# A change to a kernel

A Trainium2 kernel in raw Bass. Each change is traced through the code before it is run; then its result is given, and at the end why.

## The inputs

From the reference program:

~~~python
kernel_name = 'mk_conv_attn_hybrid_d4_conv_nchw512_r4_86b449'
~~~

The reference program's inputs, by name, type and shape:

~~~text
x: float32 [16, 128, 32, 32]
L0_conv_conv_w: float32 [128, 8, 3, 3]
L0_conv_bn1_gamma: float32 [128]
L0_conv_bn1_beta: float32 [128]
L0_conv_bn2_gamma: float32 [128]
L0_conv_bn2_beta: float32 [128]
L0_conv_prelu_a: float32 [128]
L1_conv_w_qkv: float32 [384, 128]
L1_conv_w_dw: float32 [384, 1, 5, 5]
L1_conv_w_pw: float32 [48, 8, 8]
L1_conv_w_proj: float32 [128, 256]
L1_conv_bn_gamma: float32 [128]
L1_conv_bn_beta: float32 [128]
L2_attn_wq_s: float32 [128, 128]
L2_attn_wk_s: float32 [128, 128]
L2_attn_wv_r: float32 [128, 32]
L2_attn_wq_r: float32 [128, 128]
L2_attn_wk_ret: float32 [16, 16]
L2_attn_w_out: float32 [128, 128]
L2_ffn_router_w: float32 [11, 128]
L2_ffn_W1: float32 [6, 128, 341]
L2_ffn_b1: float32 [6, 341]
L2_ffn_W2: float32 [6, 341, 128]
L2_ffn_b2: float32 [6, 128]
L3_attn_Wq: float32 [128, 4096]
L3_attn_bq: float32 [4096]
L3_attn_Wk: float32 [128, 1024]
L3_attn_bk: float32 [1024]
L3_attn_Wv: float32 [128, 1024]
L3_attn_bv: float32 [1024]
L3_attn_Wo: float32 [1024, 128]
L3_attn_bo: float32 [128]
L3_ffn_gate_w: float32 [1, 128, 8]
L3_ffn_experts: float32 [8, 128, 128]
~~~

## The kernel

This version passes the check below. Parts that the changes do not touch are left out, as marked.

~~~python
from contextlib import ExitStack
import concourse.bass as bass
from concourse import mybir
F32 = mybir.dt.float32
BF16 = mybir.dt.bfloat16
ALU = mybir.AluOpType
ACT = mybir.ActivationFunctionType
AX = mybir.AxisListType
C = 128
B = 16
HW = 32
N = HW * HW
T = B * N
CH = 512
# ... lines 15 to 17 left out
    def __init__(self, eng, sem, base=0):
        self.eng, self.sem, self.base, self.n = eng, sem, base, 0
# ... lines 20 to 23 left out
class Mem:
# ... lines 25 to 33 left out
    def sb(self, name, shape, dt=F32):
        return self.ctx.enter_context(self.nc.sbuf_tensor(f"{self.tag}_{name}", shape, dt))
    def ps(self, name, shape, dt=F32):
        return self.ctx.enter_context(self.nc.psum_tensor(f"{self.tag}_{name}", shape, dt))
    def sem(self, name):
        self.sems.append(self.nc.alloc_semaphore(f"{self.tag}_{name}"))
        return self.sems[-1]
# ... lines 41 to 44 left out
def block_mask(g, out, k):
    cols = out.shape[1]
    view = out.rearrange("p (b k) -> p b k", k=k)
# ... lines 48 to 54 left out
        s = m.sem("step")
# ... lines 56 to 73 left out
def phase_conv(nc, K, D, X):
    P = HW + 2
    TAPS = 9
    CIN = 8
    NW = CIN * TAPS
    with Mem(nc, "conv") as m:
        Y = m.sb("Y", [C, T])
# ... lines 81 to 92 left out
        acc = [m.ps(f"acc{u}", [C, CH]) for u in range(2)]
# ... lines 94 to 105 left out
        acc_ready, stat_done, acc_saved = m.sem("acc_ready"), m.sem("stat_done"), m.sem("acc_saved")
# ... lines 107 to 117 left out
        with nc.Block() as block:
# ... lines 119 to 169 left out
            def _(v):
# ... lines 171 to 228 left out
                with v.Fori(0, NCH // 2) as i:
                    for h in range(2):
                        v.wait_ge(acc_saved, 2 * i + h + 1 + 2)
                        v.bn_stats(stats[:, bass.ds(2 * i + h, 1), :],
                                   Y[:, bass.ds((2 * i + h) * CH, CH)]).then_inc(stat_done, 1)
# ... lines 234 to 260 left out
            def _(a):
# ... lines 262 to 265 left out
                a.sem_inc(acc_saved, 2)
                def signs(b, u):
                    a.activation(img[u][:, 1:HW + 1, 1:HW + 1],
                                 X[:, bass.ds(b * N, N)].rearrange("c (y x) -> c y x", x=HW), ACT.Sign,
                                 bias=sm[:, 9, bass.ds(b, 1)], scale=sm[:, 8, bass.ds(b, 1)]).then_inc(img_ready, 1)
                def save(b, h):
                    a.wait_ge(acc_ready, 2 * b + h + 1)
                    a.copy(Y[:, bass.ds(b * N + h * CH, CH)], acc[h][:, :]).then_inc(acc_saved, 1)
# ... lines 274 to 284 left out
                def affine(b):
                    yb = Y[:, bass.ds(b * N, N)]
                    a.activation(yb, yb, ACT.Identity, bias=sm[:, 10, bass.ds(b, 1)], scale=S2).then_inc(lin_ready, 1)
# ... lines 288 to 301 left out
                for b in (B - 2, B - 1):
                    a.wait_ge(res_ready, b - 1)
                    negative_part(b, b % 2)
# ... lines 305 to 316 stand in the diff
    import numpy as np
    w = w_dw.reshape(16, PARTS, HD, 5, 5).transpose(1, 0, 2, 3, 4).reshape(PARTS, 4, 32, 5, 5)
    w = w[1:]
    out = np.zeros((4, 32, 2, 4, NG), w.dtype)
    seen = set()
    for g, (gy, gx) in enumerate(PLACES):
        for t, (py, px) in enumerate(PATTERN):
            y, x = gy + py, gx + px
# ... lines 325 to 330 stand in the diff
    if not isinstance(value, int) or value > 0:
        eng.wait_ge(sem, value)
def over_batches(eng, batch):
    batch(0, 0, 0)
    batch(1, 1, 0)
    with eng.Fori(1, B // 2 - 1) as i:
        for u in range(2):
# ... lines 338 to 356 stand in the diff
        wqkv = m.sb("wqkv", [C, PARTS, C])
        wproj = m.sb("wproj", [C, 2, C])
        pwt = m.sb("pwt", [C, PARTS, 4, 32])
        dwt = m.sb("dwt", [C, 2, 4, NG])
        taps = m.sb("taps", [C, TAPS])
        wpq = m.sb("wpq", [C, C])
        dwq = m.sb("dwq", [C, N])
        mask32 = m.sb("mask32", [C, 32])
        wagg = m.sb("wagg", [C, 2, 4, NG, 32])
        densel = m.sb("densel", [C, 2, 32])
# ... lines 367 to 369 left out
        rep = m.sb("rep", [C, 2, 4, REP])
        agg = m.sb("agg", [C, 2, N])
        q_base = [m.sb(f"qb{u}", [C, N]) for u in range(2)]
        q_agg = m.sb("qa", [C, N])
        kT = m.sb("kT", [C, 9, C])
        vT = m.sb("vT", [C, 9, C + 2])
        num_w = [m.sb(f"nw{u}", [C, C]) for u in range(3)]
        den_w = [m.sb(f"dw{u}", [C, 32]) for u in range(3)]
        ksum = m.sb("ksum", [C, 1])
        rec = m.sb("rec", [C, CH])
        recs = [m.sb(f"recs{u}", [C, CH]) for u in range(2)]
# ... lines 381 to 392 stand in the diff
        acc_ready, acc_saved = m.sem("acc_ready"), m.sem("acc_saved")
        rep_in = {p: m.sem(f"rep_in{p}") for p in (1, 2)}
        tap_done = m.sem("tap_done")
        tp_ready, tp_saved = m.sem("tp_ready"), m.sem("tp_saved")
        vk_ready, vk_saved = m.sem("vk_ready"), m.sem("vk_saved")
        q_ready = m.sem("q_ready")
        den_ready, den_read, rec_ready = m.sem("den_ready"), m.sem("den_read"), m.sem("rec_ready")
        nb_ready, rb_ready, recs_ready, o_ready = (m.sem(x) for x in ("nb_ready", "rb_ready", "recs_ready", "o_ready"))
        y_mm, y_saved, y_stat = m.sem("y_mm"), m.sem("y_saved"), m.sem("y_stat")
        y_out = [m.sem("y_out0"), m.sem("y_out1")]
        def window(u, p, dy, dx, rows=HW):
            at = MARGIN + dy * SIDE + dx
            return pad[u][:, p, at:at + rows * SIDE].rearrange("c (y x) -> c y x", x=SIDE)[:, :, 0:HW]
        def interior(u, p, row, rows):
            return window(u, p, 2 + row, 2, rows)
# ... lines 408 to 412 left out
        def acc_aggregate(b, last):
            return 12 * b + (6 if last else 12)
        def tp_base(b):
            return 10 * b - 4 if not isinstance(b, int) or b else 0
        def tp_aggregate(b, last):
            return 10 * b + (6 if last else 12)
        def vk_base(b):
            return 2 * b - 1 if not isinstance(b, int) or b else 0
        def vk_aggregate(b, last):
            return 2 * b + (1 if last else 2)
        with nc.Block() as block:
            @block.sync
            def _(sp):
                sp.dma_start(wqkv[:, :, :], D["w_qkvT"]).then_inc(w_in, 16)
                sp.dma_start(wproj[:, :, :], D["w_projT"]).then_inc(w_in, 16)
# ... lines 428 to 430 left out
                def replicate(b, u):
                    for p in (1, 2):
                        sp.wait_ge(acc_saved, 12 * b + 2 * p if not isinstance(b, int) or b else 2 * p + 2)
                        for j in range(4):
                            for t in range(4):
                                sp.dma_start(rep[32 * t:32 * t + 32, p - 1, j, :],
                                             pad[u][32 * j:32 * j + 32, p, SHIFTS[t]:SHIFTS[t] + REP]).then_inc(rep_in[p], 16)
                over_batches(sp, lambda b, u, last: replicate(b, u))
            @block.gpsimd
            def _(g):
# ... lines 441 to 456 left out
                with g.Fori(0, B) as b:
                    for h in range(2):
                        g.wait_ge(y_saved, 2 * b + h + 1)
                        g.dma_start(D["proj"][:, bass.ds(b * N + h * CH, CH)], y[h][:, :]).then_inc(y_out[h], 16)
# ... lines 461 to 463 left out
            def _(pe):
                pe.wait_ge(w_in, 80)
                pe.wait_ge(wagg_ready, 1)
                pe.wait_ge(const_ready, 1)
                def project(b):
# ... lines 469 to 498 stand in the diff
                        c = step[2]
                        p, lo, hi = fills(9 if base else 8)[c]
                        n = tp_base(b) if base else tp_aggregate(b, last)
                        if c == 0:
                            pe.wait_ge(acc_saved, (acc_project(b) if base else acc_aggregate(b, last)) + 6)
# ... lines 504 to 508 left out
                        for r in range(lo, hi):
                            source = pad[u][:, p, ROW0 + r * C:ROW0 + (r + 1) * C] if base else agg[:, p - 1, r * C:(r + 1) * C]
                            done = pe.transpose(tp[c % 2][:, r - lo, :], source, K["ident"][:, :])
# ... lines 512 to 527 stand in the diff
                                at = 32 * (2 * h + z)
                                done = pe.matmul(dp[at:at + 32, :], w[:, :], q[:, h * CH:(h + 1) * CH], start=True, stop=True)
                        done.then_inc(den_ready, 1)
                    elif kind == "nr":
                        h = step[1]
                        pe.wait_ge(rec_ready, b + 1)
                        if h == 0:
                            pe.wait_ge(tp_saved, tp_aggregate(b, True) + 4 if last or isinstance(b, int) and b == B - 2
                                       else tp_base(b + 2) + 4)
# ... lines 537 to 539 left out
                        for z in range(2):
                            at = 32 * (2 * h + z)
                            done = pe.matmul(rb[z][:, :], spread[at:at + 32, :], rec[at:at + 32, :], start=True, stop=True)
                        done.then_inc(rb_ready, 1)
                        for z, (w, q) in enumerate(((num_w[u], q_base[u]), (num_w[2], q_agg))):
                            for r in range(4):
                                rows, out = slice(32 * r, 32 * r + 32), (r + z) % 4 * 32
                                done = pe.matmul(nb[z][out:out + 32, :], w[rows, rows], q[rows, h * CH:(h + 1) * CH],
                                                 start=True, stop=True)
                        done.then_inc(nb_ready, 1)
# ... lines 550 to 574 stand in the diff
                v.wait_ge(w_in, 80)
                step(v.reduce_sum(mask32[:, :], K["mask8"][:, :].rearrange("p (t c) -> p c t", t=4), AX.X))
                step(v.tensor_tensor(wpq[:, :], pwt[:, 0, :, :].rearrange("p j c -> p (j c)"), K["mask8"][:, :], ALU.mult))
# ... lines 578 to 580 left out
                for p in range(2):
                    step(v.tensor_tensor(wagg[:, p, :, :, :],
                                         pwt[:, p + 1, :, :].rearrange("p j (o c) -> p j o c", o=1).to_broadcast([C, 4, NG, 32]),
                                         dwt[:, p, :, :].rearrange("p j (g o) -> p j g o", o=1).to_broadcast([C, 4, NG, 32]),
                                         ALU.mult))
                v.sem_inc(wagg_ready, 1)
                step(v.memset(densel[:, :, :], 0.0))
                for s in range(2):
                    step(v.tensor_copy(densel[:, s, 16 * s:16 * s + 16], K["mask8"][:, 0:C:HD]))
                v.wait_ge(const_ready, 1)
                def work(step, b, u, last):
                    kind = step[0]
                    base = "base" in step
# ... lines 594 to 604 stand in the diff
                        v.wait_ge(den_read, b + 1)
                        v.reciprocal(rec[:, :], rec[:, :]).then_inc(rec_ready, 1)
                    elif kind == "nr":
                        h = step[1]
                        v.wait_ge(nb_ready, 2 * b + h + 1)
                        wait_if(v, y_mm, 2 * b + h)
                        for z in range(2):
                            v.wait_ge(recs_ready, 4 * b + 2 * h + z + 1)
                            v.tensor_tensor(o[z][:, :], nb[z][:, :], recs[z][:, :], ALU.mult).then_inc(o_ready, 1)
                def tap(b, u, t):
                    image = window(u, 0, *divmod(t, 5))
                    out = dwq[:, :].rearrange("c (y x) -> c y x", x=HW)
                    if t == 0:
                        wait_if(v, acc_ready, 12 * b + 6)
                        v.tensor_scalar(out, image, taps[:, 0:1], None, ALU.mult).then_inc(tap_done, 1)
                    else:
                        v.wait_ge(tap_done, TAPS * b + t)
                        v.scalar_tensor_tensor(out, image, taps[:, t:t + 1], out, ALU.mult, ALU.add).then_inc(tap_done, 1)
                def statistics(b):
                    for h in range(2):
                        v.wait_ge(y_saved, 2 * b + h + 1)
                        v.bn_stats(stats[:, bass.ds(2 * b + h, 1), :], y[h][:, :]).then_inc(y_stat, 1)
                for step in BASE_STEPS:
# ... lines 628 to 638 stand in the diff
                        statistics(b - 1)
                over_batches(v, batch)
                for step in OUTPUTS:
                    work(step, B - 1, 1, True)
                statistics(B - 1)
            @block.scalar
            def _(a):
                a.wait_ge(pad_zero, 2)
                def project(b, u):
                    n = acc_project(b)
                    for c in range(6):
                        p, h = divmod(c, 2)
                        if h == 0 and (not isinstance(b, int) or b >= 2):
                            if p == 0:
                                a.wait_ge(tap_done, TAPS * (b - 1))
                            else:
# ... lines 655 to 661 stand in the diff
                    cols = slice(h * CH, (h + 1) * CH)
                    if part == 2:
                        a.activation(q_agg[:, cols], acc[h][:, :], ACT.Relu).then_inc(acc_saved, 1)
# ... lines 665 to 671 stand in the diff
                        p, lo, hi = fills(9 if base else 8)[c]
                        n, k = (tp_base(b), vk_base(b)) if base else (tp_aggregate(b, last), vk_aggregate(b, last))
                        if c == 0:
                            wait_if(a, vk_ready, k)
                        a.wait_ge(tp_ready, n + c + 1)
                        if p == 1:
                            a.activation(kT[:, lo:hi, :], tp[c % 2][:, 0:hi - lo, :], ACT.Relu).then_inc(tp_saved, 1)
                        else:
                            a.copy(vT[:, lo:hi, 0:C], tp[c % 2][:, 0:hi - lo, :]).then_inc(tp_saved, 1)
                    elif step[0] == "nr":
                        h = step[1]
                        a.wait_ge(rb_ready, 2 * b + h + 1)
                        for z in range(2):
                            wait_if(a, o_ready, 4 * b + 2 * h + z - 1)
                            a.copy(recs[z][:, :], rb[z][:, :]).then_inc(recs_ready, 1)
                    elif step[0] == "y":
                        h = step[1]
# ... lines 689 to 695 stand in the diff
                def batch(b, u, last):
# ... lines 697 to 704 stand in the diff
                        chunk(b, c, last)
                over_batches(a, batch)
                for step in OUTPUTS:
                    work(step, B - 1, True)
def phase_linatt_norm(nc, K, D, X):
    with Mem(nc, "lan") as m:
        y = [m.sb(f"y{u}", [C, 2 * N]) for u in range(2)]
# ... lines 712 to 714 left out
        S, T0, V = (cv[:, i:i + 1] for i in range(3))
# ... lines 716 to 719 left out
        W = 2 * N
        NT = T // W
        with nc.Block() as block:
            @block.sync
            def _(sp):
                def load(k, u):
                    sp.dma_start(y[u][:, :], D["proj"][:, bass.ds(k * W, W)]).then_inc(y_in[u], 16)
# ... lines 727 to 763 left out
def over(eng, total, step, r=2, peel=1):
    for n in range(r * peel):
        step(n, n % r, False)
    with eng.Fori(peel, total // r - 1) as i:
        for u in range(r):
            step(r * i + u, u, False)
    for n in range(total - r, total):
        step(n, n % r, n == total - 1)
# ... lines 772 to 774 left out
    def __init__(self, m, K, X, r=2):
        self.K, self.X, self.r = K, X, r
# ... lines 777 to 844 left out
def phase_attn_prep(nc, K, D, X):
    R = 4
    with Mem(nc, "ap") as m:
# ... lines 848 to 853 left out
        part = [m.sb(f"part{w}", [C, 2, 3, CH], BF16) for w in range(R)]
# ... lines 855 to 865 left out
        with nc.Block() as block:
# ... lines 867 to 892 left out
                def step(n, w, last):
                    ln.gpsimd(g, n, w % 2)
                    if not isinstance(n, int) or n > 1:
                        lows(n - 2, (w - 2) % R)
# ... lines 897 to 900 left out
            def _(pe):
# ... lines 902 to 905 left out
                def step(n, u, last):
                    ln.tensor_back(pe, n, u)
                    if ahead(n):
                        ln.tensor_front(pe, n + 2, u)
                    pe.wait_ge(ln.saved, n + 1)
                    for z, w in enumerate((wq, wk)):
                        wait_if(pe, left1, 2 * n - 1 + z)
                        pe.matmul(pz[z][:, :], w[:, :], xc[u][:, :], start=True, stop=True).then_inc(z_ready, 1)
                    for h in range(2):
                        wait_if(pe, uv_saved, 2 * n - 1 + h)
                        for r in range(2):
                            k = 2 * h + r
                            done = pe.matmul(puv[h][:, r, :], xc[u][:, k * C:(k + 1) * C], wuv[:, :], start=True, stop=True)
                        done.then_inc(uv_ready, 1)
# ... lines 920 to 931 left out
                def step(n, w, last):
                    u = w % 2
                    wait_if(v, uv_ready, 2 * n - 2)
                    ln.vector_save(v, n, xc[u][:, :])
                    if not isinstance(n, int) or n > 0:
                        results(n - 1, (w - 1) % R)
                    if ahead(n):
                        ln.vector_stats(v, n + 2, u)
# ... lines 940 to 955 left out
                def step(n, w, last):
                    if not isinstance(n, int) or n > 0:
                        mids(n - 1, (w - 1) % R)
                    if not last:
                        ln.scalar(a, n + 1, (w + 1) % 2)
                    if ahead(n, 3):
                        ln.sync(a, n + 3, (w + 1) % 2)
                    for z in range(2):
                        a.wait_ge(z_ready, 2 * n + z + 1)
                        wait_if(a, z_out[w], 16 // R * (n - w))
                        a.activation(part[w][:, z, 0, :], pz[z][:, :], ACT.Copy, scale=SCALE if z == 0 else 1.0).then_inc(high, 1)
# ... lines 967 to 978 left out
SLOTS = 4
# ... lines 980 to 989 left out
def side_work(k, first, last):
    post = not first
    work = []
# ... lines 993 to 1012 left out
def phase_attn(nc, K, D, X):
# ... lines 1014 to 1018 left out
    with Mem(nc, "at") as m:
# ... lines 1020 to 1037 left out
        S = [m.ps(f"S{u}", [C, CH]) for u in range(RING)]
        num = m.ps("num", [C, CH])
        den = m.ps("den", [C, CH])
# ... lines 1041 to 1059 left out
        def side_at(b, what, last=False):
# ... lines 1061 to 1083 left out
        with nc.Block() as block:
            @block.sync
            def _(sp):
# ... lines 1087 to 1093 left out
                def rows(b, u, z):
# ... lines 1095 to 1132 left out
            def _(g):
# ... lines 1134 to 1140 left out
                def retrieve(b, h, part, tokens):
                    done = (0, 1, 4, 7, 7, 9, 10)[part]
# ... lines 1143 to 1231 left out
                def values(b, u, k):
                    g, j = divmod(k, 8)
                    if k == 0:
                        pe.wait_ge(rv_in[u], 8 * (b - u) + 16)
                    if j == 0:
                        wait_if(pe, num_saved, 4 * b + g)
                    pe.wait_ge(p_ready, HEADS * b + 4 * k + 4)
                    for i in range(QUAD):
                        last = pe.matmul(num[32 * i:32 * i + 32, :], rvt[u][:, j, :], P[k % SLOTS][:, i, :],
                                         start=(j == 0), stop=(j == 7))
                    last.then_inc(pv_done, 1)
# ... lines 1243 to 1391 left out
def phase_norm(nc, K, X, Y, tag, tokens=None):
    with Mem(nc, tag) as m:
        R = 4
# ... lines 1395 to 1405 left out
                def step(n, u, last):
                    if tokens is None:
                        ln.scalar(a, n, u)
                        return
                    wait_if(a, tok_out[u], 16 // R * (n - u))
                    ln.scalar(a, n, u)
                    a.wait_ge(ln.xt_ready, n + 1)
                    a.dma_start(tokens[bass.ds(n * CH, CH), :].rearrange("(r p) c -> p r c", p=C), ln.xt[u][:, :, :])\
                     .then_inc(tok_out[u], 16)
# ... lines 1415 to 1420 left out
                def step(n, u, last):
                    ln.tensor_back(pe, n, u)
                    if ahead(n, R):
                        ln.tensor_front(pe, n + R, u)
# ... lines 1425 to 1429 left out
                def step(n, u, last):
                    ln.vector_save(v, n, Y[:, bass.ds(n * CH, CH)])
                    if ahead(n, R):
                        ln.vector_stats(v, n + R, u)
# ... lines 1434 to 1439 left out
FT = 16
# ... lines 1441 to 1446 left out
        for j, part in enumerate(parts):
            w[i, j] = part / 6
    return w
def phase_router(nc, K, D, Y, wcol, b2w):
    with Mem(nc, "rt") as m:
# ... lines 1452 to 1465 left out
        px = m.ps("px", [C, FT, B])
# ... lines 1467 to 1471 left out
        NM, SUM, V1, V2, R1, S = (cv[:, i:i + 1] for i in range(6))
# ... lines 1473 to 1537 left out
def phase_ffn(nc, K, D, X, Y, wcol, b2w):
    R = 4
    LEAD = 2
    with Mem(nc, "ff") as m:
# ... lines 1542 to 1551 left out
        with nc.Block() as block:
# ... lines 1553 to 1558 left out
            def _(pe):
# ... lines 1560 to 1565 left out
                def batch(b, u, last):
                    pe.wait_ge(w2_ready, b + 1)
                    for j in range(ITEMS):
# ... lines 1569 to 1576 left out
                        done = pe.matmul(po[half][:, :], w2s[u][:, f, :], hs[j % R][:, :],
# ... lines 1578 to 1610 left out
def phase_gqa(nc, K, D, X, Y):
    GH = G8 * H4
    TL = N // C
    with Mem(nc, "gq") as m:
# ... lines 1615 to 1647 left out
        with nc.Block() as block:
# ... lines 1649 to 1654 left out
                def step(b, u, last):
                    wait_if(sp, s_mm, b - 1)
                    sp.dma_start(ys[u][:, :], Y[:, bass.ds(b * N, N)]).then_inc(y_in[u], 16)
                over(sp, B, step)
            @block.tensor
            def _(pe):
# ... lines 1661 to 1691 left out
                def step(b, u, last):
                    if not isinstance(b, int) or b + 2 < B:
                        scores(b + 2, u)
                    pe.wait_ge(a_ready, b + 1)
                    for h in range(2):
                        wait_if(pe, x_ready, 2 * b - 1 + h)
                        pe.matmul(po[h][:, :], A[u][:, :], Y[:, bass.ds(b * N + h * CH, CH)], start=True, stop=True).then_inc(o_mm, 1)
                    if not last:
                        sums(b + 1)
# ... lines 1701 to 1707 left out
            def _(v):
# ... lines 1709 to 1764 left out
                def step(b, u, last):
                    st = Chain(v, dstep, NW * b + FIRST)
                    if not last:
                        below_max(b + 1, st)
                    mixing(b, u, st)
                    if not last:
                        weights(b + 1, st)
                        assert st.n == NW
                    for h in range(2):
                        v.wait_ge(o_mm, 2 * b + h + 1)
                        xb = X[:, bass.ds(b * N + h * CH, CH)]
                        v.scalar_tensor_tensor(xb, po[h][:, :], bias[u][:, :], xb, ALU.add, ALU.add).then_inc(x_ready, 1)
                over(v, B, step)
E8 = 8
ITERS = 8
# ... lines 1780 to 1786 stand in the diff
        G = m.sb("G", [C, NT, E8])
        tmp = m.sb("tmp", [C, NT, E8])
        cg = m.sb("cg", [C, NT, E8])
        mask = m.sb("mask", [C, NT, E8], BF16)
        oneb = m.sb("oneb", [C, C], BF16)
        lower = m.sb("lower", [C, C], BF16)
        uu = m.sb("uu", [C, NT])
        ss = m.sb("ss", [C, NT])
        vv = m.sb("vv", [C, E8])
        part = m.sb("part", [C, E8])
# ... lines 1797 to 1805 left out
        before = m.sb("before", [C, E8, NT])
# ... lines 1807 to 1810 left out
        rows = m.sb("rows", [C, E8, 2, C])
        tile_of, base, rank, tok = (m.sb(x, [C, E8]) for x in ("tile_of", "base", "rank", "tok"))
# ... lines 1813 to 1835 left out
        with nc.Block() as block:
            @block.sync
            def _(sp):
                sp.wait_ge(const_ready, 1)
                for j in range(4):
# ... lines 1841 to 1847 stand in the diff
            def _(g):
                step = Chain(g, pool)
                step(g.memset(gw[:, :, :], 0.0))
# ... lines 1851 to 1861 left out
            def _(pe):
                pe.wait_ge(g_in, 64)
                pe.wait_ge(const_ready, 2)
                def step(n, u, last):
                    wait_if(pe, g_copied, n - 1)
                    for j in range(4):
                        done = pe.matmul(pp[u][:, :, :].rearrange("p t e -> p (t e)"), gw[:, j, :],
                                         Y[:, bass.ds((4 * n + j) * CH, CH)], start=(j == 0), stop=(j == 3))
                    done.then_inc(g_mm, 1)
                    if not isinstance(n, int) or n:
                        tokens(n - 1, 1 - u)
                def tokens(n, u):
                    pe.wait_ge(g_copied, n + 1)
                    wait_if(pe, g_saved, n - 1)
                    for k in range(4):
                        done = pe.transpose(pq[u][:, :, :].rearrange("p t e -> p (t e)")[:, k * C:(k + 1) * C],
                                            gT[u][:, k * C:(k + 1) * C], K["ident"][:, :])
                    done.then_inc(g_tp, 1)
                over(pe, NG4, step, 2, 2)
                tokens(NG4 - 1, 1)
                for i in range(ITERS):
                    pe.wait_ge(v_ready, i + 1)
                    pe.matmul(pr[:, :], K["ones"][:, :], part[:, :], start=True, stop=True).then_inc(pe_s, 1)
# ... lines 1885 to 1900 left out
                for e in range(E8):
                    h, at = e // 4, slice((e % 4) * C, (e % 4 + 1) * C)
# ... lines 1903 to 1911 left out
            def _(a):
                def step(n, u, last):
                    a.wait_ge(g_mm, n + 1)
                    wait_if(a, g_tp, n - 1)
                    a.copy(gT[u][:, :], pp[u][:, :, :].rearrange("p t e -> p (t e)")).then_inc(g_copied, 1)
                over(a, NG4, step)
            @block.vector
            def _(v):
# ... lines 1920 to 2001 left out
                for h in range(2):
                    four = slice(4 * h, 4 * h + 4)
                    for dst, bank in ((onehotT[:, four, :], pp), (rows[:, four, 0, :], pq), (rows[:, four, 1, :], pw)):
# ... lines 2005 to 2007 left out
                pair = [flat(found[k]).rearrange("p (e z n) -> p e z n", z=2, n=C) for k in range(4)]
                for k in range(4):
# ... lines 2010 to 2034 stand in the diff
            @block.gpsimd
            def _(g):
                for e in range(E8):
                    g.indirect_dma_start(got[:, e, :], None, D["tokens"], bass.IndirectOffsetOnAxis(ap=ids[:, e:e + 1], axis=0))\
                     .then_inc(got_in, 16)
                for e in range(E8):
# ... lines 2041 to 2057 stand in the diff
                    pe.wait_ge(got_in, 16 * E8)
                    wait_if(pe, t_saved, e - 1)
                    pe.transpose(pt[e % 2][:, :], got[:, e, :], K["ident"][:, :]).then_inc(t_ready, 1)
                pe.wait_ge(e_in, 16)
                for e in range(E8):
                    pe.wait_ge(t_saved, e + 1)
# ... lines 2064 to 2076 stand in the diff
                    v.wait_ge(t_ready, e + 1)
                    v.tensor_copy(gotT[:, e, :], pt[e % 2][:, :]).then_inc(t_saved, 1)
                for e in range(E8):
                    v.wait_ge(o_mm, e + 1)
                    v.tensor_scalar(give[:, e, :], po[e % 2][:, :], ws[:, e:e + 1], None, ALU.mult).then_inc(o_saved, 1)
                def step(b, u, last):
                    for h in range(2):
                        v.wait_ge(x_mm, 2 * b + h + 1)
                        xb = X[:, bass.ds(b * N + h * CH, CH)]
                        v.tensor_tensor(xb, xb, px[u][h][:, :, :].rearrange("p r c -> p (r c)"), ALU.add).then_inc(x_ready, 1)
                over(v, B, step)
            @block.scalar
            def _(a):
                def step(b, u, last):
                    a.wait_ge(x_ready, 2 * b + 2)
                    a.dma_start(D["out"][bass.ds(b, 1)].rearrange("o c n -> c (o n)"), X[:, bass.ds(b * N, N)]).then_inc(out[u], 16)
# ... lines 2093 to 2095 left out
def build(nc, D):
    with ExitStack() as ctx:
        def sb(name, shape, dt=F32):
            return ctx.enter_context(nc.sbuf_tensor(name, shape, dt))
        K = {"ident": sb("ident", [C, C]), "ones": sb("ones", [C, C]),
             "neghalf": sb("neghalf", [C, C]), "mask8": sb("mask8", [C, C]),
             "eps": sb("eps", [C, 4]), "negone": sb("negone", [C, 4]),
             "stats": sb("bnstats", [C, NCH, 6])}
        X = sb("X", [C, T])
# ... lines 2105 to 2107 left out
        D["res"] = nc.dram_tensor("res", [T, C], F32).ap()
# ... lines 2109 to 2115 left out
        with Mem(nc, "ffn") as m:
            Y = m.sb("Y", [C, T])
            wcol, b2w = m.sb("wcol", [C, FT, B]), m.sb("b2w", [C, B])
            phase_norm(nc, K, X, Y, "n2")
            phase_router(nc, K, D, Y, wcol, b2w)
            phase_ffn(nc, K, D, X, Y, wcol, b2w)
        with Mem(nc, "gqa") as m:
            Y = m.sb("Y", [C, T])
            phase_norm(nc, K, X, Y, "n3")
# ... lines 2125 to 2134 stand in the diff
    w = x["L0_conv_conv_w"]
    out = {"x": x["x"].reshape(B, C, N),
           "conv_w": w.reshape(C, 72),
# ... lines 2138 to 2142 left out
    out["w_projT"] = np.stack([w[:, 0], np.roll(w[:, 1], 32, axis=0)], axis=1)
# ... lines 2144 to 2176 left out
    arrays, D = {}, {}
    for name, a in data.items():
        arrays[f"in_{name}_dram"] = a
        D[name] = nc.dram_tensor(f"in_{name}_dram", a.shape, mybir.dt.from_np(a.dtype), kind="ExternalInput").ap()
# ... lines 2181 to 2184 left out
~~~

## The check

Each version is built for the chip and then run in the instruction-level simulator with its race detector on. The run must end, and the outputs must be finite and agree with the reference within bounds. A version can fail by a data race, a semaphore race, a deadlock, NaN or inf, wrong values, a read of memory that it has not written, or a refusal by the build. The simulator fills memory that was never written with NaN and refuses most reads of bytes that still belong to an earlier tile. The race detector takes semaphore waits and drains, with what follows from them, as order. Queue order serves between TensorE's matmuls and transposes, except in the row-tile case below; on another engine it does not order a compute instruction's write after an earlier compute instruction's read, whatever the distance. It also counts as data races, when nothing orders them, two engines on one PSUM bank and 32-partition quadrant, reads included; two matmuls from different row tiles of one tiling mode into one bank and quadrant; and two Pool instructions in which different Q7 cores both read or both write the same 16 partitions, the cores being counted from each operand's start partition. A wait on an engine's compute instruction covers its earlier compute instructions. Most reads of SBUF or PSUM bytes last written under another tensor's name are refused, padding included.

## Change 1, to the kernel above

~~~diff
--- before.py
+++ after.py
@@ -305,12 +305,16 @@
 HD = 8
 PARTS = 3
 SIDE = 36
-PATTERN = ((0, 0), (0, 1), (0, 3), (1, 3))
-PLACES = ((0, 1), (0, 0), (1, -1), (1, 1), (2, 0), (3, -1), (3, 1), (4, 0))
-NG = len(PLACES)
+PATTERN = ((0, 0), (0, 1), (0, 2), (0, 3))
+PLACES = tuple((y, 0) for y in range(5))
+SINGLES = tuple((y, 4) for y in range(5))
+NF = len(PLACES)
+NG = NF + len(SINGLES)
+SLOTS = 4 * NF + len(SINGLES)
+FIRST_SINGLE = 2 * NF
 SHIFTS = tuple(SIDE * y + x for y, x in PATTERN)
 MARGIN = 1
-REP = SIDE * SIDE + 2
+REP = SIDE * SIDE + 6
 PAD = MARGIN + REP + max(SHIFTS) + 2
 EPS_ATT = 1e-15
 def tap_weights(w_dw):
@@ -325,6 +329,9 @@
             if 0 <= y < 5 and 0 <= x < 5 and (y, x) not in seen:
                 seen.add((y, x))
                 out[t, :, :, :, g] = w[:, :, :, y, x].transpose(2, 0, 1)
+    for s, (y, x) in enumerate(SINGLES):
+        seen.add((y, x))
+        out[:, :, :, :, NF + s] = w[:, :, :, y, x].transpose(2, 0, 1)
     assert len(seen) == 25
     return out.reshape(C, 2, 4, NG)
 def wait_if(eng, sem, value):
@@ -338,19 +345,18 @@
             batch(2 * i + u, u, 0)
     batch(B - 2, 0, 0)
     batch(B - 1, 1, 1)
-SLOT = {0: [("tp", "agg", 0), ("tp", "agg", 1)], 2: [("tp", "agg", 2), ("tp", "agg", 3)], 5: [("vk", "agg")],
-        8: [("den",), ("tp", "base", 0), ("tp", "base", 1)], 10: [("tp", "base", 2), ("tp", "base", 3)],
-        14: [("nr", 0)], 18: [("y", 0), ("nr", 1)], 22: [("y", 1), ("tp", "base", 4), ("tp", "base", 5)],
-        26: [("vk", "base")]}
+SLOT = {0: [("tp", "agg", 0), ("tp", "agg", 1)], 2: [("tp", "agg", 2), ("tp", "agg", 3)], 4: [("vk", "agg")],
+        6: [("den",), ("tp", "base", 0), ("tp", "base", 1)], 8: [("tp", "base", 2), ("tp", "base", 3)],
+        12: [("nr", 0)], 17: [("y", 0), ("nr", 1)], 21: [("y", 1), ("tp", "base", 4), ("tp", "base", 5)],
+        23: [("vk", "base")]}
 BASE_STEPS = [s for g in sorted(SLOT) for s in SLOT[g] if "base" in s]
 OUTPUTS = [s for g in sorted(SLOT) for s in SLOT[g] if "base" not in s]
 TAPS = 25
-EARLY = 4
-BUSY = (5, 6, 8, 9, 10, 11, 14, 15, 18, 26, 27)
-TAP_AFTER = [g for g in range(4 * NG) if g not in BUSY]
-assert EARLY + len(TAP_AFTER) == TAPS
+TAPS_AT = {4: 12, 6: 1, 12: 5, 17: 6, 21: 1}
+DRAIN_AT = {FIRST_SINGLE + len(SINGLES) - 1: (0, 1), SLOTS - NF - 1: (2,), SLOTS - 1: (3,)}
+assert sum(TAPS_AT.values()) == TAPS
 def slot_work(first, last):
-    for g in range(4 * NG):
+    for g in range(SLOTS):
         yield g, [s for s in SLOT.get(g, ()) if not (last if "base" in s else first)]
 def phase_linatt(nc, K, D, X):
     with Mem(nc, "la") as m:
@@ -381,12 +387,12 @@
         o = [m.sb(f"o{u}", [C, CH]) for u in range(2)]
         y = [m.sb(f"y{u}", [C, CH]) for u in range(2)]
         stats = K["stats"]
-        acc = [m.ps(f"acc{u}", [C, CH]) for u in range(2)]
+        acc = [m.ps(f"acc{u}", [C, CH]) for u in range(4)]
         rb = [m.ps(f"rb{u}", [C, CH]) for u in range(2)]
         tp = [bank[:, :].rearrange("p (r c) -> p r c", c=C) for bank in rb]
-        vkp = m.ps("vkp", [C, CH])
         nb = [m.ps(f"nb{u}", [C, CH]) for u in range(2)]
-        dp = m.ps("dp", [C, CH])
+        vkp = {"agg": acc[3], "base": acc[1]}
+        dp, yp = acc[2], acc[0]
         w_in = m.sem("w_in")
         pool, vec = m.sem("pool"), m.sem("vec")
         const_ready, pad_zero, wagg_ready = m.sem("const_ready"), m.sem("pad_zero"), m.sem("wagg_ready")
@@ -469,30 +475,58 @@
                     n = acc_project(b)
                     for c in range(6):
                         p, h = divmod(c, 2)
-                        wait_if(pe, acc_saved, n + c - 1)
-                        pe.matmul(acc[h][:, :], wqkv[:, p, :], X[:, bass.ds(b * N + h * CH, CH)],
+                        wait_if(pe, acc_saved, n + c - 3)
+                        pe.matmul(acc[(c + 2) % 4][:, :], wqkv[:, p, :], X[:, bass.ds(b * N + h * CH, CH)],
                                   start=True, stop=True).then_inc(acc_ready, 1)
-                def group(b, n, i):
-                    c, g = divmod(i, NG)
+                def view(rows, p, h, j, gy, gx):
+                    at = MARGIN + (gy + 16 * h) * SIDE + gx
+                    return rep[rows, p - 1, j, at:at + 16 * SIDE].rearrange("c (y x) -> c y x", x=SIDE)[:, :, 0:HW]
+                def four_taps(b, n, c, g, last):
                     p, h = c // 2 + 1, c % 2
-                    if g == 0:
-                        pe.wait_ge(rep_in[p], 256 * b + 256)
-                        wait_if(pe, acc_saved, n + c - 1)
-                    gy, gx = PLACES[g]
-                    at = MARGIN + (gy + 16 * h) * SIDE + gx
+                    if g == 0 and c < 2:
+                        if h == 0:
+                            pe.wait_ge(rep_in[1], 256 * b + 256)
+                        wait_if(pe, acc_saved, n if last else n + c - 3)
+                    if g == NF - 1 and c == 1:
+                        pe.wait_ge(rep_in[2], 256 * b + 256)
+                        wait_if(pe, acc_saved, n)
+                        if not isinstance(b, int) or b:
+                            pe.wait_ge(den_read, b)
+                            pe.wait_ge(vk_saved, vk_aggregate(b - 1, False) + 1)
                     for j in range(4):
-                        view = rep[:, p - 1, j, at:at + 16 * SIDE].rearrange("c (y x) -> c y x", x=SIDE)
-                        last = pe.matmul(acc[h][32 * j:32 * j + 32, :], wagg[:, p - 1, j, g, :],
-                                         view[:, :, 0:HW], start=(g == 0), stop=(g == NG - 1))
-                    if g == NG - 1:
-                        last.then_inc(acc_ready, 1)
-                def queries(b, n):
+                        done = pe.matmul(acc[c][32 * j:32 * j + 32, :], wagg[:, p - 1, j, g, :],
+                                         view(slice(0, C), p, h, j, *PLACES[g]),
+                                         start=(c < 2 and g == 0), stop=(c >= 2 and g == NF - 1))
+                    if c >= 2 and g == NF - 1:
+                        done.then_inc(acc_ready, 1)
+                def one_tap(s):
+                    y, x = SINGLES[s]
+                    for c in (2, 3, 0, 1):
+                        p, h = c // 2 + 1, c % 2
+                        rows = slice(32 * c, 32 * c + 32)
+                        for j in range(4):
+                            done = pe.matmul(acc[c][32 * j:32 * j + 32, :], wagg[rows, p - 1, j, NF + s, :],
+                                             view(rows, p, h, j, y - PATTERN[c][0], x - PATTERN[c][1]),
+                                             start=(c >= 2 and s == 0), stop=(c < 2 and s == len(SINGLES) - 1))
+                        if c < 2 and s == len(SINGLES) - 1:
+                            done.then_inc(acc_ready, 1)
+                def taps_at(b, n, i, last):
+                    if i < FIRST_SINGLE:
+                        four_taps(b, n, *divmod(i, NF), last)
+                    elif i < FIRST_SINGLE + len(SINGLES):
+                        one_tap(i - FIRST_SINGLE)
+                    else:
+                        four_taps(b, n, *divmod(i - len(SINGLES), NF), last)
+                def queries(b, n, last):
                     pe.wait_ge(tap_done, TAPS * b + TAPS)
+                    wait_if(pe, y_saved, 2 * b)
                     for h in range(2):
-                        wait_if(pe, acc_saved, n + 4 + h - 1)
+                        pe.wait_ge(acc_saved, n + 1 + h)
+                        if h == 1 and not last:
+                            pe.wait_ge(vk_saved, vk_base(b + 1) + 1)
                         pe.matmul(acc[h][:, :], wpq[:, :], dwq[:, h * CH:(h + 1) * CH], start=True, stop=True)\
                           .then_inc(acc_ready, 1)
-                def work(step, b, u, last):
+                def work(step, b, u, last, n_acc):
                     kind = step[0]
                     base = "base" in step
                     if kind == "tp":
@@ -512,16 +546,16 @@
                         done.then_inc(tp_ready, 1)
                     elif kind == "vk":
                         tiles = 9 if base else 8
-                        n, k = (tp_base(b), vk_base(b)) if base else (tp_aggregate(b, last), vk_aggregate(b, last))
+                        n = tp_base(b) if base else tp_aggregate(b, last)
+                        pe.wait_ge(acc_saved, n_acc + 2 if base else n_acc)
                         pe.wait_ge(tp_saved, n + len(fills(tiles)))
-                        wait_if(pe, vk_saved, k)
                         for r in range(tiles):
-                            done = pe.matmul(vkp[:, 0:C + 1], kT[:, r, :], vT[:, r, 0:C + 1],
+                            done = pe.matmul(vkp[step[1]][:, 0:C + 1], kT[:, r, :], vT[:, r, 0:C + 1],
                                              start=(r == 0), stop=(r == tiles - 1))
                         done.then_inc(vk_ready, 1)
                     elif kind == "den":
                         pe.wait_ge(vk_saved, vk_aggregate(b, last) + 1)
-                        wait_if(pe, y_saved, 2 * b)
+                        pe.wait_ge(acc_saved, n_acc)
                         pe.wait_ge(q_ready, b + 1)
                         for h in range(2):
                             for z, (w, q) in enumerate(((den_w[u], q_base[u]), (den_w[2], q_agg))):
@@ -550,25 +584,26 @@
                     else:
                         h = step[1]
                         pe.wait_ge(o_ready, 4 * b + 2 * h + 2)
+                        pe.wait_ge(acc_saved, n_acc + 1)
                         if h == 1:
                             pe.wait_ge(y_saved, 2 * b + 1)
-                        pe.matmul(dp[:, :], wproj[:, 0, :], o[0][:, :], start=True, stop=False)
-                        pe.matmul(dp[:, :], wproj[:, 1, :], o[1][:, :], start=False, stop=True).then_inc(y_mm, 1)
+                        pe.matmul(yp[:, :], wproj[:, 0, :], o[0][:, :], start=True, stop=False)
+                        pe.matmul(yp[:, :], wproj[:, 1, :], o[1][:, :], start=False, stop=True).then_inc(y_mm, 1)
                 project(0)
                 for step in BASE_STEPS:
-                    work(step, 0, 0, False)
+                    work(step, 0, 0, False, 4)
                 def batch(b, u, last):
                     if not last:
                         project(b + 1)
                     n = acc_aggregate(b, last)
                     for i, steps in slot_work(isinstance(b, int) and b == 0, last):
-                        group(b, n, i)
+                        taps_at(b, n, i, last)
                         for step in steps:
-                            work(step, b + 1 if "base" in step else b - 1, 1 - u, False)
-                    queries(b, n)
+                            work(step, b + 1 if "base" in step else b - 1, 1 - u, False, n)
+                    queries(b, n, last)
                 over_batches(pe, batch)
                 for step in OUTPUTS:
-                    work(step, B - 1, 1, True)
+                    work(step, B - 1, 1, True, acc_aggregate(B - 1, True) + 4)
             @block.vector
             def _(v):
                 step = Chain(v, vec)
@@ -594,11 +629,12 @@
                     if kind == "vk":
                         w, s = (u, 0) if base else (2, 1)
                         v.wait_ge(vk_ready, (vk_base(b) if base else vk_aggregate(b, last)) + 1)
+                        v.tensor_tensor(num_w[w][:, :], vkp[step[1]][:, 0:C], K["mask8"][:, :], ALU.mult)
+                        v.tensor_scalar(den_w[w][:, :], densel[:, s, :], vkp[step[1]][:, C:C + 1], None, ALU.mult)\
+                         .then_inc(vk_saved, 1)
                         if base:
                             v.tensor_scalar(q_base[u][:, :].rearrange("c (y x) -> c y x", x=HW), interior(u, 0, 0, HW),
                                             0.0, None, ALU.max).then_inc(q_ready, 1)
-                        v.tensor_tensor(num_w[w][:, :], vkp[:, 0:C], K["mask8"][:, :], ALU.mult)
-                        v.tensor_scalar(den_w[w][:, :], densel[:, s, :], vkp[:, C:C + 1], None, ALU.mult).then_inc(vk_saved, 1)
                     elif kind == "den":
                         v.wait_ge(den_ready, b + 1)
                         v.tensor_scalar(rec[:, :], dp[:, :], EPS_ATT, None, ALU.add).then_inc(den_read, 1)
@@ -628,11 +664,11 @@
                     work(step, 0, 0, False)
                 def batch(b, u, last):
                     first = isinstance(b, int) and b == 0
-                    for t in range(EARLY):
-                        tap(b, u, t)
+                    t = 0
                     for i, steps in slot_work(first, last):
-                        if i in TAP_AFTER:
-                            tap(b, u, EARLY + TAP_AFTER.index(i))
+                        for t in range(t, t + TAPS_AT.get(i, 0)):
+                            tap(b, u, t)
+                        t += i in TAPS_AT
                         for step in steps:
                             work(step, b + 1 if "base" in step else b - 1, 1 - u, False)
                     if not first:
@@ -655,7 +691,7 @@
                                 a.wait_ge(rep_in[p], 256 * (b - 1))
                                 a.wait_ge(tp_ready, tp_base(b - 2) + 3 * p)
                         a.wait_ge(acc_ready, n + c + 1)
-                        a.copy(interior(u, p, 16 * h, 16), acc[h][:, :].rearrange("c (y x) -> c y x", x=HW)).then_inc(acc_saved, 1)
+                        a.copy(interior(u, p, 16 * h, 16), acc[(c + 2) % 4][:, :].rearrange("c (y x) -> c y x", x=HW)).then_inc(acc_saved, 1)
                 def chunk(b, c, last):
                     a.wait_ge(acc_ready, acc_aggregate(b, last) + c + 1)
                     part, h = c // 2, c % 2
@@ -665,7 +701,7 @@
                     else:
                         if h == 0:
                             wait_if(a, tp_ready, tp_aggregate(b - 1, False) + 2 * part + 2 if not isinstance(b, int) or b else 0)
-                        a.copy(agg[:, part, cols], acc[h][:, :]).then_inc(acc_saved, 1)
+                        a.copy(agg[:, part, cols], acc[c][:, :]).then_inc(acc_saved, 1)
                 def work(step, b, last):
                     if step[0] == "tp":
                         base, c = "base" in step, step[2]
@@ -689,7 +725,7 @@
                         a.wait_ge(y_mm, 2 * b + h + 1)
                         wait_if(a, y_stat, 2 * b + h - 1)
                         wait_if(a, y_out[h], 16 * b)
-                        a.copy(y[h][:, :], dp[:, :]).then_inc(y_saved, 1)
+                        a.copy(y[h][:, :], yp[:, :]).then_inc(y_saved, 1)
                 project(0, 0)
                 for step in BASE_STEPS:
                     work(step, 0, False)
@@ -697,8 +733,8 @@
                     if not last:
                         project(b + 1, 1 - u)
                     for i, steps in slot_work(isinstance(b, int) and b == 0, last):
-                        if i % NG == NG - 1:
-                            chunk(b, i // NG, last)
+                        for c in DRAIN_AT.get(i, ()):
+                            chunk(b, c, last)
                         for step in steps:
                             work(step, b + 1 if "base" in step else b - 1, False)
                     for c in (4, 5):
@@ -1780,7 +1816,7 @@
 TOP = N // E8
 NT = T // C
 CLIP = 1e-10
-def phase_route(nc, K, D, Y, ids, ws):
+def phase_route(nc, K, D, Y, ids, places, ws):
     with Mem(nc, "sk") as m:
         gw = m.sb("gw", [C, 4, C])
         gT = [m.sb(f"gT{u}", [C, CH]) for u in range(2)]
@@ -1841,7 +1877,7 @@
                     sp.dma_start(gw[:, j, 32 * j:32 * j + E8], D["gate_w"]).then_inc(g_in, 16)
                 sp.wait_ge(const_ready, 2)
                 for k in range(NT // 16):
-                    sp.dma_start(D["res"][k * 16 * C:(k + 1) * 16 * C, :].rearrange("(t p) c -> p t c", p=C),
+                    sp.dma_start(D["res"].rearrange("(p t) c -> p t c", p=C)[:, 16 * k:16 * k + 16, :],
                                  zeros[:, :, :]).then_inc(zero_out, 16)
                 sp.wait_ge(zero_out, 16 * (NT // 16))
             @block.gpsimd
@@ -2010,25 +2046,26 @@
                     step(v.tensor_tensor(sel[:, 2 * k:2 * k + 2, :], pair[k][:, :, 0, :], bc_n(rank[:, 2 * k:2 * k + 2]), ALU.is_le))
                 step(v.reduce_sum(tok[:, :], sel[:, :, :], AX.X))
                 step(v.scalar_tensor_tensor(ids[:, :], tile_of[:, :], float(C), tok[:, :], ALU.mult, ALU.add))
+                step(v.scalar_tensor_tensor(places[:, :], tok[:, :], float(NT), tile_of[:, :], ALU.mult, ALU.add))
                 step(v.tensor_tensor(sel[:, :, :], token[:, :].rearrange("p (o n) -> p o n", o=1).to_broadcast([C, E8, C]),
                                      bc_n(tok[:, :]), ALU.is_equal))
                 for k in range(4):
                     step(v.tensor_tensor(sel[:, 2 * k:2 * k + 2, :], sel[:, 2 * k:2 * k + 2, :], pair[k][:, :, 1, :], ALU.mult))
                 step(v.reduce_sum(ws[:, :], sel[:, :, :], AX.X))
-def phase_experts(nc, K, D, X, ids, ws):
+def phase_experts(nc, K, D, X, ids, places, ws):
     TI = N // C
     with Mem(nc, "ex") as m:
         ew = m.sb("ew", [C, E8, C])
         got = m.sb("got", [C, E8, C])
         gotT = m.sb("gotT", [C, E8, C])
         give = m.sb("give", [C, E8, C])
-        rows = [m.sb(f"rows{u}", [C, TI, C]) for u in range(2)]
+        rows = [m.sb(f"rows{u}", [C, TI, C]) for u in range(4)]
         pt = [m.ps(f"pt{u}", [C, C]) for u in range(2)]
         po = [m.ps(f"po{u}", [C, C]) for u in range(2)]
         px = [[m.ps(f"px{u}{h}", [C, 4, C]) for h in range(2)] for u in range(2)]
         e_in, got_in = m.sem("e_in"), m.sem("got_in")
         t_ready, t_saved, o_mm, o_saved, added = (m.sem(x) for x in ("t_ready", "t_saved", "o_mm", "o_saved", "added"))
-        rows_in = [m.sem("rows_in0"), m.sem("rows_in1")]
+        rows_in = [m.sem(f"rows_in{u}") for u in range(4)]
         out = [m.sem("out0"), m.sem("out1")]
         x_mm, x_ready = m.sem("x_mm"), m.sem("x_ready")
         with nc.Block() as block:
@@ -2041,17 +2078,17 @@
                     g.wait_ge(o_saved, e + 1)
                     if e:
                         g.wait_ge(added, 16 * e)
-                    g.indirect_dma_start(D["res"], bass.IndirectOffsetOnAxis(ap=ids[:, e:e + 1], axis=0), give[:, e, :], None,
+                    g.indirect_dma_start(D["res"], bass.IndirectOffsetOnAxis(ap=places[:, e:e + 1], axis=0), give[:, e, :], None,
                                          compute_op=ALU.add).then_inc(added, 16)
             @block.sync
             def _(sp):
                 sp.dma_start(ew[:, :, :], D["experts"]).then_inc(e_in, 16)
                 sp.wait_ge(added, 16 * E8)
                 def step(b, u, last):
-                    wait_if(sp, x_mm, 2 * b - 2)
-                    sp.dma_start(rows[u][:, :, :], D["res"][bass.ds(b * N, N), :].rearrange("(t p) c -> p t c", p=C))\
+                    wait_if(sp, x_mm, 2 * b - 6)
+                    sp.dma_start(rows[u][:, :, :], D["res"].rearrange("(p t) c -> p t c", p=C)[:, bass.ds(b * TI, TI), :])\
                       .then_inc(rows_in[u], 16)
-                over(sp, B, step)
+                over(sp, B, step, 4)
             @block.tensor
             def _(pe):
                 for e in range(E8):
@@ -2064,13 +2101,13 @@
                     wait_if(pe, o_saved, e - 1)
                     pe.matmul(po[e % 2][:, :], gotT[:, e, :], ew[:, e, :], start=True, stop=True).then_inc(o_mm, 1)
                 def step(b, u, last):
-                    pe.wait_ge(rows_in[u], 8 * (b - u) + 16)
+                    pe.wait_ge(rows_in[u], 4 * (b - u) + 16)
                     for h in range(2):
                         wait_if(pe, x_ready, 2 * b + h - 3)
                         for r in range(4):
-                            done = pe.transpose(px[u][h][:, r, :], rows[u][:, 4 * h + r, :], K["ident"][:, :])
+                            done = pe.transpose(px[u % 2][h][:, r, :], rows[u][:, 4 * h + r, :], K["ident"][:, :])
                         done.then_inc(x_mm, 1)
-                over(pe, B, step)
+                over(pe, B, step, 4)
             @block.vector
             def _(v):
                 for e in range(E8):
@@ -2125,10 +2162,11 @@
             phase_gqa(nc, K, D, X, Y)
         with Mem(nc, "moe") as m:
             Y = m.sb("Y", [C, T])
-            ids, ws = m.sb("ids", [C, E8], mybir.dt.int32), m.sb("ws", [C, E8])
+            ids, places = (m.sb(x, [C, E8], mybir.dt.int32) for x in ("ids", "places"))
+            ws = m.sb("ws", [C, E8])
             phase_norm(nc, K, X, Y, "n4", D["tokens"])
-            phase_route(nc, K, D, Y, ids, ws)
-            phase_experts(nc, K, D, X, ids, ws)
+            phase_route(nc, K, D, Y, ids, places, ws)
+            phase_experts(nc, K, D, X, ids, places, ws)
 def layout(inputs):
     import numpy as np
     x = {k: np.asarray(v) for k, v in inputs.items()}
~~~

### Trace

1. Hunks in order.
   - Constants: new `PATTERN`, `PLACES` (5), `SINGLES` (5), `NF`=5, `NG`=10, `SLOTS`=25, `FIRST_SINGLE`=10, `REP`+4.
   - `tap_weights`: column-4 taps are written to groups `NF + s`.
   - `SLOT` re-keyed; `TAPS_AT` and `DRAIN_AT` added; `slot_work` ranges over `SLOTS`.
   - PSUM: `acc` goes from 2 to 4 banks. `vkp` becomes `acc[3]`/`acc[1]`, `dp` becomes `acc[2]`, `yp` is `acc[0]`.
   - PE: `project` uses `acc[(c + 2) % 4]`. `four_taps`, `queries` and `work` get new waits on `acc_saved`, `vk_saved`, `den_read`, `y_saved`; `one_tap` and `taps_at` are new.
   - DVE: `vkp` is read before `q_base`; the taps are placed by `TAPS_AT`.
   - ACT: `project`, `chunk`, `y` and `DRAIN_AT` follow the banks.
   - `phase_route`/`phase_experts`: `res` row order p-major, new `places`, 4 `rows` buffers and semaphores.

2. Bank count in linatt: acc 4 + rb 2 + nb 2 = 8. Before it was acc 2 + rb 2 + vkp 1 + nb 2 + dp 1 = 8. The eight banks fit. `tap_weights`: `PATTERN`×`PLACES` covers x=0..3 for y=0..4, which is 20 taps, and `SINGLES` adds 5. `len(seen)` is 25, so the assert closes. `TAPS_AT` sums to 12+1+5+6+1 = 25 and closes too.

3. Row tiles in `one_tap`. `rows = slice(32 * c, 32 * c + 32)` writes only `acc[c]`, so bank c receives only row tile c. The other writes to those banks, in `four_taps`, `project`, `queries` and `work`, use 128 rows. Does any bank and quadrant meet two different row tiles of one mode there? No: the bank index is the row-tile index. Address check: for c=3, x − 3 = 1 at x=4; replica 3 is shifted by 3, giving column 4. Correct.

4. Accumulation flags. c=0,1: start at g=0 of `four_taps`, stop at the last single. c=2,3: start at single 0, stop at g=4. Each j is its own quadrant, so one start clears only its own group's bits, which agrees with the Trainium skill's PSUM page on zero regions. Closed.

5. First trips of `project` on PE. `acc_aggregate(0, False)` is 12, which follows project(0) and project(1) with six increments each, so `acc_project(0)`=0 and `acc_project(1)`=6. project(0): c=0..5 go to banks 2,3,0,1,2,3, with c=4 waiting for `acc_saved` 1 and c=5 for 2. Those are the saves of c=0 and c=1. Closed.

6. Then `BASE_STEPS` for batch 0, sorted by slot: tp base 0..5, then `("vk", "base")`, which is last. PE runs `pe.wait_ge(acc_saved, n_acc + 2 ...)` = 6, then the matmuls into `vkp["base"]` = `acc[1]`, then `done.then_inc(vk_ready, 1)`. DVE waits `vk_ready` ≥ 1 and reads `vkp[step[1]][:, 0:C]` and column C of `acc[1]`, with `vk_saved` going to 1 after the second read.

7. PE's next instructions are `batch(0)` → `project(1)`, n=6. Waits `n + c - 3`: c=0 needs 3, c=1 needs 4, c=2 needs 5, c=3 needs 6. The c=3 matmul writes `acc[(3 + 2) % 4]` = `acc[1]`. Does anything here order it after DVE's reads of `acc[1]`? `acc_saved` 6 was already required before the vk matmuls, and it is incremented by ACT for project(0), which waits for no later DVE work. The removed `wait_if(pe, vk_saved, k)` is gone, and the previously separate bank `vkp` is gone as well. `project` is printed in full and has no `vk_saved` wait.

8. Does a later wait cover it? In `queries`, `if h == 1 and not last: pe.wait_ge(vk_saved, vk_base(b + 1) + 1)` guards the base product of b+1 before the project of b+2. For base 0 there is no preceding `queries`, and queries(0) waits for vk_base(1)+1 = 2, long after project(1). The base-0 read and the write of project(1) c=3 are therefore unordered, on every schedule: DVE reads one bank and PE writes the same bank, columns 0..128 included. The three matmuls in between take time but give no order.

9. Other banks at the same point: project(1) c=0,1,4,5 write acc[2] and acc[3], which ACT alone read before and whose saves are waited for; c=2 writes acc[0], whose save 3 is below 5. Only acc[1] is open.

10. `slot_work` reads `SLOTS` when it is called. The module later has `SLOTS = 4` at column 0, used by `P[k % SLOTS]` in `phase_attn`. `phase_linatt` is run from `build` after the module has loaded. Is the range 25 or 4? It is 4, because a module global is looked up at the call. `DRAIN_AT` kept 25 since it was computed at definition.

11. Consequence: i runs 0..3. On DVE, `TAPS_AT.get(i, 0)` is 0 for all of these, so no `tap` is ever issued and `tap_done` stays 0. PE issues four groups of c=0 and then `queries(0)`: `pe.wait_ge(tap_done, TAPS * b + TAPS)` = 25, never met. ACT, after project(1), waits in chunk 4 for `acc_ready` ≥ 12 + 5 = 17 with only 12 given. This is a certain hang, but it comes after project(1) in PE's stream.

12. The `res` hunk. Token index tile·128 + tok is stored at tok·NT + tile, by `places`. Rows are read as `(p t) c -> p t c` with t in b·TI.., so token p of tile t is at p·NT + t. This matches. Zeroing covers t in 16-wide slices for all of NT=128. `rows_in[u]` waits 4(b − u)+16, which for b=4, u=0 is 32, the second load. `x_mm` 2b − 6 at b=4 is 2, so batch 0 has been transposed. Closed. `places` is written by DVE through the same chain as `ids`. Closed.

13. Weighing. Two faults are certain: the unordered reuse of `acc[1]` between DVE's base-0 read and PE's project(1) c=3 write, and the hang from `SLOTS` being 4. The race lies before the hang in PE's stream, since the write is issued before `queries(0)` blocks. A detector that reports accesses as they run meets the race first; one that reports only a finished run would show the hang. The forecast is a data race on the PSUM bank, with the hang as the alternative.

Verdict before the run: it fails with a data race (chance of passing: 2 in 100).

### Result

The version failed with a data race.

~~~text
PsumBankConflict: PSUM bank conflict (core 0): DVE READ(la_acc1) and the earlier PE WRITE(la_acc1) both use PSUM bank 1, partitions 0-31, and nothing orders them: the earlier instruction is PE instruction #327 and engine DVE is only synchronized with PE instructions through #323.
Prior Instruction I-1099 :  PE Matmult wait:S[la_acc_saved]>=6 out=[dt.float32@la_acc1_set:[[512, 128], [1, 512]]] in=[dt.float32@X_set+1536:[[16384, 128], [1, 512]], dt.float32@la_wqkv_set+128:[[384, 128], [1, 128]]] start_tensor_calc=True stop_tensor_calc=True tile_size=(128, 128) tile_position=(0, 0)  update:S[la_acc_ready]++1
Current Instruction I-1643 : DVE TensorTensor wait:S[la_vk_ready]>=1 out=[dt.float32@la_nw0_set:[[128, 128], [1, 128]]] in=[dt.float32@la_acc1_set:[[512, 128], [1, 128]], dt.float32@mask8_set:[[128, 128], [1, 128]]] op=AluOpType.mult 
~~~

## Trying a fix

Steps 7 and 8 found this: I-1099, PE #327, is `project(1)` c=3 writing `acc[1]` after `la_acc_saved` 6, and I-1643 is the DVE base-0 read, DVE knowing PE through #323. PE needs `vk_saved` 1 first. Step 10's `SLOTS` collision needs its own name.

~~~diff
--- before.py
+++ after.py
@@ -311,5 +311,5 @@
 NF = len(PLACES)
 NG = NF + len(SINGLES)
-SLOTS = 4 * NF + len(SINGLES)
+TAP_SLOTS = 4 * NF + len(SINGLES)
 FIRST_SINGLE = 2 * NF
 SHIFTS = tuple(SIDE * y + x for y, x in PATTERN)
@@ -354,8 +354,8 @@
 TAPS = 25
 TAPS_AT = {4: 12, 6: 1, 12: 5, 17: 6, 21: 1}
-DRAIN_AT = {FIRST_SINGLE + len(SINGLES) - 1: (0, 1), SLOTS - NF - 1: (2,), SLOTS - 1: (3,)}
+DRAIN_AT = {FIRST_SINGLE + len(SINGLES) - 1: (0, 1), TAP_SLOTS - NF - 1: (2,), TAP_SLOTS - 1: (3,)}
 assert sum(TAPS_AT.values()) == TAPS
 def slot_work(first, last):
-    for g in range(SLOTS):
+    for g in range(TAP_SLOTS):
         yield g, [s for s in SLOT.get(g, ()) if not (last if "base" in s else first)]
 def phase_linatt(nc, K, D, X):
@@ -593,4 +593,5 @@
                 for step in BASE_STEPS:
                     work(step, 0, 0, False, 4)
+                pe.wait_ge(vk_saved, vk_base(0) + 1)
                 def batch(b, u, last):
                     if not last:
~~~

The wait for `vk_saved` 1 comes after the base-0 product is issued and before `project(1)`, so DVE can always meet it; later batches keep the wait in `queries`. `TAP_SLOTS` stays 25, so all 25 taps and every drain are issued, while `phase_attn` keeps `SLOTS` at 4. Recounting the steady-state waits for each bank finds no gap. The risk is the tap schedule, never yet run in full, and left-out waits around it. Chance of passing: 83 in 100.

The patched version passed the check.

The run confirms both mends: the wait orders DVE's base-0 reads before PE reuses `acc[1]`, and the `TAP_SLOTS` rename lets the run end with right values. The patched version was not run on a chip, and no run tested the wait or the rename alone. This is a cure. The one wait also holds `project(1)` c=0 to c=2, whose banks DVE does not read there; it gives up that overlap, once, in the prologue.

## Why change 1 failed

The deciding rule, from the check, is that two engines' accesses to one PSUM bank and quadrant must be ordered. Before the change `vkp` had its own bank, and `wait_if(pe, vk_saved, k)` guarded its reuse.

The second fault's rule is Python's: a function looks a module global up when it is called, so `slot_work` would have met the later `SLOTS = 4`.

A chip is exposed to the first fault too: by the Trainium skill's PSUM page, overlap raises `PSUM_COLLISION` and corrupts reads; a late read would also find project data. Not run on a chip.

The trace in hindsight. The forecast was right. Steps 6 to 8 decided it and hold. The result settles step 13's doubt about which fault shows first: the race. The hang of steps 10 and 11 was not shown by a run of its own, since the race stopped the failing version first. By the code it is real: `TAPS_AT` has no key in 0..3, so `tap_done` never reaches 25. The patched version lacks it, because `TAP_SLOTS` now feeds `slot_work` and `DRAIN_AT`.

To carry over. When separate PSUM tensors are folded into a shared ring of banks, check for each write that it is ordered after the last reads on every other engine, by its own wait or by what earlier waits imply, in the prologue as well as the steady loop. Also check that a new module constant's name is not bound again later in the file when a function reads it at its call.
